# A change to a kernel

A Trainium2 kernel in raw Bass. Each change is traced through the code before it is run; then its result is given, and at the end why.

## The inputs

From the reference program:

~~~python
kernel_name = 'mk_gnn_preln_d1_gnn_r8_5683ff'
_drawn_inputs = setup_inputs
def setup_inputs(seed: int=0):
    np.random.seed(seed)
    _w = jnp.asarray
    def _rec_inputs():
        import jax
        import jax.numpy as jnp
        _gk = jax.random.key(seed)
        x = -8.776e-05 + 1 * jax.random.normal(jax.random.fold_in(_gk, 1), (1250, 512), jnp.float32)
        src = jax.random.randint(jax.random.fold_in(_gk, 2), (40000,), 0, 1250, jnp.int32)
        dst = jnp.minimum((1250 * jax.random.uniform(jax.random.fold_in(_gk, 3), (40000,)) ** 2.0).astype(jnp.int32), 9999)
        _o = jnp.argsort(dst, stable=True)
        src = src[_o]
        dst = dst[_o]
        return (x, src, dst)
    x, src, dst = _rec_inputs()
    def _L0_gnn_setup():
        import jax, jax.numpy as jnp
        import numpy as np
        N_NODES = 1250
        N_EDGES = 20000
        D_FEAT = 512
        OUT_CH = 512
        key = jax.random.key(seed)
        k1, k2, k3, k4 = jax.random.split(key, 4)
        x = jax.random.normal(k1, (N_NODES, D_FEAT), dtype=jnp.float32)
        edge_index = jax.random.randint(k2, (N_EDGES, 2), 0, N_NODES, dtype=jnp.int64)
        W = jax.random.normal(k3, (OUT_CH, 2 * D_FEAT), dtype=jnp.float32) / np.sqrt(2 * D_FEAT)
        b = jax.random.normal(k4, (OUT_CH,), dtype=jnp.float32) * 0.01
        return {'x': x, 'edge_index': edge_index, 'num_local_nodes': N_NODES, 'W': W, 'b': b}
    _L0_gnn_all = _L0_gnn_setup()
    _L0_gnn_in = {k: v for k, v in _L0_gnn_all.items() if k in ('W', 'b')}
    del _L0_gnn_all
    return {'x': x, 'src': src, 'dst': dst, 'L0_gnn_W': _L0_gnn_in['W'], 'L0_gnn_b': _L0_gnn_in['b']}
def setup_inputs(seed=0):
    import zlib
    import numpy as np
    out = dict(_drawn_inputs(seed))
    spreads = {}
    factors = {'L0_gnn_b': 4.142}
    for name, (base, spread) in spreads.items():
        noise = np.random.default_rng([zlib.crc32(name.encode()), seed]).standard_normal(out[name].shape)
        drawn = base * np.exp(spread * noise) if base else spread * noise
        out[name] = jnp.asarray(drawn.astype(out[name].dtype))
    for name, factor in factors.items():
        out[name] = (out[name] * factor).astype(out[name].dtype)
    return out
~~~

## The kernel

This version passes the check below. Lines that stand in the diff are not repeated here, as marked.

~~~python
from contextlib import ExitStack
import concourse.bass as bass
from concourse import mybir
ALU = mybir.AluOpType
ACT = mybir.ActivationFunctionType
F32 = mybir.dt.float32
F16 = mybir.dt.float16
BF16 = mybir.dt.bfloat16
I32 = mybir.dt.int32
P = 128
EPS = 1e-5
GROUP = 2
def bass_gnn_edge_messages(nc, x, src, dst, wt, bias, out):
    N, D = x.shape
    (E,) = src.shape
    KC = D // P
    NB = -(-N // P)
    LAST = N - (NB - 1) * P
    EP = max(p for p in range(1, P + 1) if E % p == 0)
    EC = E // EP
    GS = GROUP * P
# ... lines 22 to 33 stand in the diff
        def sem(name):
            return ctx.enter_context(nc.semaphore(name))
        bank = [ctx.enter_context(nc.psum_tensor(f"bank{i}", [P, 512], F32)) for i in range(8)]
        acc = sb("acc", [P, NB, D], F32)
        w_sb = sb("w_sb", [P, 2 * KC, D], F32)
        b_sb = sb("b_sb", [P, D], F32)
        iota1 = sb("iota1", [P, P], F32)
        iota16 = sb("iota16", [P, NT], F16)
        pcol = sb("pcol", [P, 1], F32)
# ... lines 43 to 49 stand in the diff
        tmp_i = sb("tmp_i", [EP, EC], I32)
# ... lines 51 to 64 stand in the diff
        ngr = sb("ngr", [P, NB], F32)
# ... lines 66 to 72 stand in the diff
        std = sb("std", [P, NB], F32)
        rstd = sb("rstd", [P, NB], F32)
        nmr = sb("nmr", [P, NB], F32)
        h = sb("h", [P, 2, D], F32)
        hT = sb("hT", [P, 2, D], F32)
        v_out = sb("v_out", [P, 2, D], F32)
# ... lines 79 to 147 stand in the diff
            sp.dma_start(out[(NB - 1) * P:N, :], acc[0:LAST, NB - 1, :]).then_inc(out_stored, 16)
            sp.wait_ge(out_stored, 32)
        @block.gpsimd
        def _(pool):
            nc.gpsimd.memset(acc[:, NB - 1, :], 0.0).then_inc(rest_zero, 1)
            nc.gpsimd.iota(iota1[:], pattern=[[1, P]], base=1, channel_multiplier=0,
                           allow_small_or_imprecise_dtypes=True).then_inc(consts, 1)
            nc.gpsimd.iota(pcol[:], pattern=[[1, 1]], base=1, channel_multiplier=1,
                           allow_small_or_imprecise_dtypes=True).then_inc(consts, 1)
            nc.gpsimd.iota(iota16[:], pattern=[[1, NT]], base=0, channel_multiplier=0,
# ... lines 158 to 163 stand in the diff
                                        ALU.subtract).then_inc(u_rest, 1)
# ... lines 165 to 182 stand in the diff
            def link(ins):
# ... lines 184 to 198 stand in the diff
                last = nc.vector.tensor_scalar(in_blk[:, b, :], blk_f[:], float(b), None, ALU.is_equal,
# ... lines 200 to 217 stand in the diff
            link(nc.vector.tensor_scalar(ngr_i[:], tot_i[:], GS.bit_length() - 1, None, ALU.arith_shift_right))
            link(nc.vector.tensor_copy(ngr[:], ngr_i[:]))
            link(nc.vector.tensor_tensor_scan(g_end[:], ones[:, 0:NB], ngr[:], 0.0, ALU.mult, ALU.add))
            link(nc.vector.tensor_tensor(g_start[:], g_end[:], ngr[:], ALU.subtract))
            link(nc.vector.tensor_scalar(off[:], g_start[:], float(GS), -1.0, ALU.mult, ALU.add))
            link(nc.vector.tensor_tensor(off[0:EP, :], off[0:EP, :], ps_cnt[0:EP, 0:NB], ALU.add))
            for b in range(NB):
# ... lines 225 to 230 stand in the diff
            link(nc.vector.tensor_copy(pos_i[:], pos[:]))
            nc.vector.tensor_scalar(pos_hi_i[:], pos_i[:], 7, None, ALU.arith_shift_right)
# ... lines 233 to 417 stand in the diff
    from concourse.bass_utils import run_bass_kernel_spmd
    nc = bacc.Bacc("TRN2", target_bir_lowering=False, num_devices=1)
    laid = {
        "x": np.ascontiguousarray(inputs["x"]),
        "src": np.ascontiguousarray(inputs["src"]),
        "dst": np.ascontiguousarray(inputs["dst"]),
        "wt": np.ascontiguousarray(np.asarray(inputs["L0_gnn_W"]).T),
        "bias": np.ascontiguousarray(inputs["L0_gnn_b"]),
    }
    args = {k: nc.dram_tensor(f"in_{k}", a.shape, mybir.dt.from_np(a.dtype), kind="ExternalInput").ap()
            for k, a in laid.items()}
    out = nc.dram_tensor("out_0", laid["x"].shape, F32, kind="ExternalOutput").ap()
    bass_gnn_edge_messages(nc, args["x"], args["src"], args["dst"], args["wt"], args["bias"], out)
    r = run_bass_kernel_spmd(nc, [{f"in_{k}": a for k, a in laid.items()}], core_ids=[0])
    return r.results[0]["out_0"]
~~~

## The check

Each version is built for the chip and then run in the instruction-level simulator with its race detector on. The run must end, and the outputs must be finite and agree with the reference within bounds. A version can fail by a data race, a semaphore race, a deadlock, NaN or inf, wrong values, a read of memory that it has not written, or a refusal by the build. The simulator fills memory that was never written with NaN and refuses most reads of bytes that still belong to an earlier tile.

## Change 1, to the kernel above

~~~diff
--- before.py
+++ after.py
@@ -22,12 +22,21 @@
     NG = (E + NB * (GS - 1)) // GS
     NT = NG * GROUP
     assert NT <= 512 and EC % NB == 0 and D == 512
-    PR = 8
-    CPB = EC // NB
+    B = 8
+    BATCHES = EC // B
+    EARLY = 2
+    PAIRS = (NB - EARLY) // 2
+    BPT = BATCHES // PAIRS
+    FIRST = BPT // 4 * 2
     R = 8
-    R4 = 4
+    FROM_DRAM = (3, 7)
+    SPREAD = [j for j in range(R) if j not in FROM_DRAM]
+    RA = len(SPREAD)
+    M4, U3 = 4, 3
     TURNS = NT // R
+    assert (NB - EARLY) % 2 == 0 and BATCHES % PAIRS == 0 and BPT % 2 == 0 and RA % (2 * U3) == 0
     v_rows = nc.dram_tensor("v_rows", [N, D], F32, kind="Internal").ap()
+    u_rows = nc.dram_tensor("u_rows", [N, D], F32, kind="Internal").ap()
     with ExitStack() as ctx:
         def sb(name, shape, dt):
             return ctx.enter_context(nc.sbuf_tensor(name, shape, dt))
@@ -43,7 +52,9 @@
         ident = sb("ident", [P, P], F32)
         earlier = sb("earlier", [P, P], F32)
         ones = sb("ones", [P, 512], F32)
-        group_no = sb("group_no", [1, NG], F32)
+        zeros = sb("zeros", [EP, P], F16)
+        iota_b = sb("iota_b", [P, P, B], F16)
+        group_no = sb("group_no", [P, NG], F32)
         eps_col = sb("eps_col", [P, 1], F32)
         src_i = sb("src_i", [EP, EC], I32)
         dst_i = sb("dst_i", [EP, EC], I32)
@@ -51,14 +62,14 @@
         blk_i = sb("blk_i", [EP, EC], I32)
         blk_f = sb("blk_f", [EP, EC], F32)
         node1 = sb("node1", [EP, EC], F32)
-        dst_f = sb("dst_f", [EP, EC], F32)
+        dst_h = sb("dst_h", [EP, EC], F16)
         in_blk = sb("in_blk", [EP, NB, EC], F32)
         cnt = sb("cnt", [EP, NB], F32)
         running = sb("running", [EP, NB, EC], F32)
         pos = sb("pos", [EP, EC], F32)
         pos_i = sb("pos_i", [EP, EC], I32)
         pos_hi_i = sb("pos_hi_i", [EP, EC], I32)
-        pos_lo = sb("pos_lo", [EP, EC], F32)
+        pos_lo = sb("pos_lo", [EP, EC], F16)
         pos_hi = sb("pos_hi", [EP, EC], F32)
         tot_i = sb("tot_i", [P, NB], I32)
         ngr_i = sb("ngr_i", [P, NB], I32)
@@ -66,7 +77,7 @@
         g_end = sb("g_end", [P, NB], F32)
         g_start = sb("g_start", [P, NB], F32)
         off = sb("off", [P, NB], F32)
-        gb_f = sb("gb_f", [1, NG], F32)
+        gb_f = sb("gb_f", [P, NG], F32)
         gb_i = sb("gb_i", [1, NG], I32)
         stats = sb("stats", [P, NB, 6], F32)
         mv = sb("mv", [P, NB, 2], F32)
@@ -79,69 +90,104 @@
         u_f = sb("u_f", [P, 2, D], F32)
         u_r = sb("u_r", [P, 2, D], F32)
         u3 = sb("u3", [P, 3, NB, D], BF16)
-        hot_lo_d = sb("hot_lo_d", [EP, PR, P], F16)
-        hot_lo_s = sb("hot_lo_s", [EP, PR, P], F16)
-        hot_hi = sb("hot_hi", [EP, PR, NT], F16)
+        hot_lo = sb("hot_lo", [EP, 2, P, B], F16)
+        hot_lo_d = sb("hot_lo_d", [EP, 2, P, B], F16)
+        hot_lo_s = sb("hot_lo_s", [EP, 2, B, P], F16)
+        hot_hi = sb("hot_hi", [EP, 2, B, NT], F16)
         slot_dst = sb("slot_dst", [P, NT + R], I32)
+        slot_src = sb("slot_src", [P, NT + R], I32)
         slot_node1 = sb("slot_node1", [P, NT], F32)
+        node0 = sb("node0", [P, NT], F32)
         window = sb("window", [P, R], I32)
+        window_u = sb("window_u", [P, len(FROM_DRAM)], I32)
         v_t = sb("v_t", [P, R, D], F32)
         hot = sb("hot", [P, R, P], F32)
-        hotT = sb("hotT", [P, R4, P], BF16)
-        pre = sb("pre", [P, R4, D], F32)
-        msg = sb("msg", [P, R4, D], F32)
+        hotT = sb("hotT", [P, U3, P], BF16)
+        pre = sb("pre", [P, RA, D], F32)
+        msg = sb("msg", [P, M4, D], F32)
         place_d, place_s = bank[0], bank[1]
         ps_hT, ps_u, ps_v, ps_cnt = bank[2], bank[3], bank[4], bank[5]
-        ps_exp = [bank[i] for i in (0, 1, 2, 3)]
+        ps_spread = [bank[i] for i in (0, 1, 2)]
         ps_hotT = [bank[i] for i in (4, 5)]
         ps_agg = [bank[i] for i in (6, 7)]
-        src_in, dst_in, x_in, w_in, b_in = (sem(n) for n in ("src_in", "dst_in", "x_in", "w_in", "b_in"))
+        src_in, dst_in, w_in, b_in = (sem(n) for n in ("src_in", "dst_in", "w_in", "b_in"))
+        x_in = [sem(f"x_in{i}") for i in range(2)]
         rest_zero = sem("rest_zero")
         consts = sem("consts")
         masks = sem("masks")
         dve_step = sem("dve_step")
-        counted = sem("counted")
-        summed = sem("summed")
+        counted, summed = sem("counted"), sem("summed")
         mv_ready, std_ready, norm_ready = sem("mv_ready"), sem("std_ready"), sem("norm_ready")
         h_ready, hT_done, hT_ready = sem("h_ready"), sem("hT_done"), sem("hT_ready")
         u_done, v_done = sem("u_done"), sem("v_done")
         u_biased, u_hi, u_rest, u_mid, u_low = (sem(n) for n in ("u_biased", "u_hi", "u_rest", "u_mid", "u_low"))
         v_copied = sem("v_copied")
         v_stored = [sem(f"v_stored{i}") for i in range(2)]
-        operands, placed = sem("operands"), sem("placed")
-        tables, nodes_ready = sem("tables"), sem("nodes_ready")
+        u_stored = [sem(f"u_stored{i}") for i in range(2)]
+        room = sem("room")
+        lo_ready, operands_d, operands_s = sem("lo_ready"), sem("operands_d"), sem("operands_s")
+        tables, nodes_ready, src_table = sem("tables"), sem("nodes_ready"), sem("src_table")
         groups_ready = sem("groups_ready")
         window_ready = sem("window_ready")
         v_landed = [sem(f"v_landed{i}") for i in range(R)]
+        uv_landed = [sem(f"uv_landed{i}") for i in range(len(FROM_DRAM))]
         hot_ready, hotT_done, hotT_ready = sem("hot_ready"), sem("hotT_done"), sem("hotT_ready")
         spread, pre_ready, msg_ready = sem("spread"), sem("pre_ready"), sem("msg_ready")
         slot_free = sem("slot_free")
         gathers_let = sem("gathers_let")
         summed_tiles, added = sem("summed_tiles"), sem("added")
         out_stored = sem("out_stored")
-        def turns(eng, body, first, last_rest):
+        def tile(i, j):
+            return i * R + j
+        def nth_spread(i, j):
+            return (i + j // R) * RA + SPREAD.index(j % R)
+        def is_spread(j):
+            return j % R in SPREAD
+        def exists(i, j):
+            return not isinstance(i, int) or 0 <= tile(i, j) < NT
+        def at_least(i, j, n):
+            return not isinstance(i, int) or tile(i, j) >= n
+        def turns(eng, step, steps):
             for j in range(R):
-                body(j, j, 0)
+                step(0, j)
             with eng.Fori(1, TURNS) as i:
                 for j in range(R):
-                    body(i * R + j, j, i)
-            for k in range(TURNS * R, last_rest):
-                body(k, k % R, k // R)
+                    step(i, j)
+            for k in range(TURNS * R, steps):
+                step(k // R, k % R)
+        def is_block(g):
+            return not isinstance(g, int) or g < NB
+        def prepare_turns(eng, block_work, batch, ahead=False):
+            def turn(o):
+                for par in range(2):
+                    own = range(FIRST) if par == 0 else range(FIRST, BPT)
+                    if ahead:
+                        block_work(o * 2 + EARLY + par, par, o)
+                    for m in own:
+                        batch(o * BPT + m, m % 2)
+                        if m == own[1] and not ahead:
+                            block_work(o * 2 + EARLY + par, par, o)
+            with eng.Fori(0, PAIRS - 1) as o:
+                turn(o)
+            turn(PAIRS - 1)
         block = ctx.enter_context(nc.Block())
         @block.sync
         def _(sp):
+            sp.dma_start(acc[:, 0:EARLY, :], x[0:EARLY * P, :].rearrange("(b p) d -> p b d", p=P)).then_inc(x_in[0], 16)
             sp.dma_start(src_i[:], src.rearrange("(p c) -> p c", p=EP)).then_inc(src_in, 16)
+            sp.dma_start(w_sb[:], wt.rearrange("(c p) o -> p c o", p=P)).then_inc(w_in, 16)
+            sp.dma_start(acc[:, EARLY:NB - 1, :],
+                         x[EARLY * P:(NB - 1) * P, :].rearrange("(b p) d -> p b d", p=P)).then_inc(x_in[1], 16)
+            sp.wait_ge(rest_zero, 1)
+            sp.dma_start(acc[0:LAST, NB - 1, :], x[(NB - 1) * P:N, :]).then_inc(x_in[1], 16)
             sp.dma_start(dst_i[:], dst.rearrange("(p c) -> p c", p=EP)).then_inc(dst_in, 16)
-            sp.dma_start(acc[:, 0:NB - 1, :],
-                         x[0:(NB - 1) * P, :].rearrange("(b p) d -> p b d", p=P)).then_inc(x_in, 16)
-            sp.wait_ge(rest_zero, 1)
-            sp.dma_start(acc[0:LAST, NB - 1, :], x[(NB - 1) * P:N, :]).then_inc(x_in, 16)
-            sp.dma_start(w_sb[:], wt.rearrange("(c p) o -> p c o", p=P)).then_inc(w_in, 16)
             sp.dma_start(b_sb[:], bias.rearrange("(a d) -> a d", a=1).to_broadcast([P, D])).then_inc(b_in, 16)
             for g in range(NB):
                 rows = P if g < NB - 1 else LAST
                 sp.wait_ge(v_copied, g + 1)
                 sp.dma_start(v_rows[g * P:g * P + rows, :], v_out[0:rows, g % 2, :]).then_inc(v_stored[g % 2], 16)
+                sp.wait_ge(u_biased, g + 1)
+                sp.dma_start(u_rows[g * P:g * P + rows, :], u_f[0:rows, g % 2, :]).then_inc(u_stored[g % 2], 16)
             sp.wait_ge(added, NG)
             sp.dma_start(out[0:(NB - 1) * P, :].rearrange("(b p) d -> p b d", p=P),
                          acc[:, 0:NB - 1, :]).then_inc(out_stored, 16)
@@ -158,6 +204,9 @@
                            allow_small_or_imprecise_dtypes=True).then_inc(consts, 1)
             nc.gpsimd.iota(group_no[:], pattern=[[1, NG]], base=0, channel_multiplier=0,
                            allow_small_or_imprecise_dtypes=True).then_inc(consts, 1)
+            nc.gpsimd.iota(iota_b[:], pattern=[[1, P], [0, B]], base=0, channel_multiplier=0,
+                           allow_small_or_imprecise_dtypes=True).then_inc(consts, 1)
+            nc.gpsimd.memset(zeros[:], 0.0).then_inc(consts, 1)
             for g in range(NB):
                 pool.wait_ge(u_hi, g + 1)
                 nc.gpsimd.tensor_tensor(u_r[:, g % 2, :], u_f[:, g % 2, :], u3[:, 0, g, :],
@@ -165,18 +214,32 @@
                 pool.wait_ge(u_mid, g + 1)
                 nc.gpsimd.tensor_tensor(u3[:, 2, g, :], u_r[:, g % 2, :], u3[:, 1, g, :],
                                         ALU.subtract).then_inc(u_low, 1)
-            pool.wait_ge(v_stored[0], 16 * -(-NB // 2))
-            pool.wait_ge(v_stored[1], 16 * (NB // 2))
+            for par in range(2):
+                pool.wait_ge(v_stored[par], 16 * ((NB + 1 - par) // 2))
+                pool.wait_ge(u_stored[par], 16 * ((NB + 1 - par) // 2))
             pool.wait_ge(window_ready, 1)
-            def gather(t, j, i):
-                if not (isinstance(t, int) and t < R):
-                    pool.wait_ge(slot_free, t - R + 1)
+            def step(i, j):
+                if exists(i, j):
+                    if at_least(i, j, R):
+                        pool.wait_ge(slot_free, tile(i, j) - R + 1)
+                        pool.sem_inc(gathers_let, 1)
+                    nc.gpsimd.indirect_dma_start(
+                        out=v_t[:, j, :], out_offset=None, in_=v_rows,
+                        in_offset=bass.IndirectOffsetOnAxis(ap=window[:, j:j + 1], axis=0),
+                    ).then_inc(v_landed[j], 16)
+                if not is_spread(j - 3) and exists(i, j - 3) and at_least(i, j - 3, 0):
+                    jj = (j - 3) % R
+                    n = FROM_DRAM.index(jj)
+                    if not at_least(i, j - 3, R):
+                        pool.wait_ge(window_ready, 2)
+                    pool.wait_ge(v_landed[jj], 16 * (i + (j - 3) // R + 1))
                     pool.sem_inc(gathers_let, 1)
-                nc.gpsimd.indirect_dma_start(
-                    out=v_t[:, j, :], out_offset=None, in_=v_rows,
-                    in_offset=bass.IndirectOffsetOnAxis(ap=window[:, j:j + 1], axis=0),
-                ).then_inc(v_landed[j], 16)
-            turns(pool, gather, 0, NT)
+                    nc.gpsimd.indirect_dma_start(
+                        out=v_t[:, jj, :], out_offset=None, in_=u_rows,
+                        in_offset=bass.IndirectOffsetOnAxis(ap=window_u[:, n:n + 1], axis=0),
+                        compute_op=ALU.add,
+                    ).then_inc(uv_landed[n], 16)
+            turns(pool, step, NT + 3)
         @block.vector
         def _(dve):
             chain = [0]
@@ -184,15 +247,34 @@
                 chain[0] += 1
                 ins.then_inc(dve_step, 1)
                 dve.wait_ge(dve_step, chain[0])
+            def statistics(first, last, part):
+                dve.wait_ge(x_in[part], 16 if part == 0 else 32)
+                for b in range(first, last):
+                    rows = P if b < NB - 1 else LAST
+                    ins = nc.vector.bn_stats(stats[0:rows, b, :], acc[0:rows, b, :])
+                link(ins)
+                for b in range(first, last):
+                    rows = P if b < NB - 1 else LAST
+                    ins = nc.vector.bn_aggr(mv[0:rows, b, :], stats[0:rows, b, :])
+                ins.then_inc(mv_ready, 1)
+            def norms(first, last, part):
+                dve.wait_ge(std_ready, part + 1)
+                link(nc.vector.reciprocal(rstd[:, first:last], std[:, first:last]))
+                nc.vector.scalar_tensor_tensor(nmr[:, first:last], mv[:, first:last, 0], -1.0, rstd[:, first:last],
+                                               ALU.mult, ALU.mult).then_inc(norm_ready, 1)
             nc.vector.memset(ones[:], 1.0)
             nc.vector.memset(eps_col[:], EPS)
+            nc.vector.memset(mv[:, NB - 1, :], 0.0)
             nc.vector.memset(slot_dst[:, NT:NT + R], 0)
-            dve.wait_ge(consts, 4)
+            nc.vector.memset(slot_src[:, NT:NT + R], 0)
+            dve.wait_ge(consts, 5)
             nc.vector.tensor_scalar(ident[:], iota1[:], pcol[:], None, ALU.is_equal)
             nc.vector.tensor_scalar(earlier[:], iota1[:], pcol[:], None, ALU.is_gt).then_inc(masks, 1)
+            statistics(0, EARLY, 0)
             dve.wait_ge(src_in, 16)
             nc.vector.tensor_scalar(blk_i[:], src_i[:], 7, None, ALU.arith_shift_right)
             link(nc.vector.tensor_scalar(tmp_i[:], src_i[:], P - 1, None, ALU.bitwise_and))
+            norms(0, EARLY, 0)
             nc.vector.tensor_scalar(node1[:], tmp_i[:], 1.0, None, ALU.add)
             link(nc.vector.tensor_copy(blk_f[:], blk_i[:]))
             for b in range(NB):
@@ -200,18 +282,14 @@
                                                ALU.add, accum_out=cnt[:, b:b + 1])
             last.then_inc(counted, 1)
             dve.wait_ge(dst_in, 16)
-            nc.vector.tensor_copy(dst_f[:], dst_i[:])
-            dve.wait_ge(x_in, 32)
-            for b in range(NB):
-                rows = P if b < NB - 1 else LAST
-                last = nc.vector.bn_stats(stats[0:rows, b, :], acc[0:rows, b, :])
-            link(last)
-            nc.vector.memset(mv[:, NB - 1, :], 0.0)
-            link(nc.vector.bn_aggr(mv[:, 0, :], stats[:, 0, :]))
-            for b in range(1, NB):
-                rows = P if b < NB - 1 else LAST
-                last = nc.vector.bn_aggr(mv[0:rows, b, :], stats[0:rows, b, :])
-            last.then_inc(mv_ready, 1)
+            nc.vector.tensor_copy(dst_h[:], dst_i[:])
+            dve.wait_ge(b_in, 16)
+            def bias_u(g, par, o):
+                dve.wait_ge(u_done, g + 1)
+                if o is not None:
+                    dve.wait_ge(u_low, g - 1)
+                    dve.wait_ge(u_stored[par], 16 * (o + 1))
+                nc.vector.tensor_tensor(u_f[:, par, :], ps_u[:], b_sb[:], ALU.add).then_inc(u_biased, 1)
             dve.wait_ge(counted, 1)
             dve.wait_ge(summed, 1)
             link(nc.vector.tensor_scalar(tot_i[:], ps_cnt[:, 16:16 + NB], float(GS - 1), None, ALU.add))
@@ -225,6 +303,7 @@
                 last = nc.vector.tensor_tensor_scan(running[:, b, :], ones[0:EP, 0:EC], in_blk[:, b, :],
                                                     off[0:EP, b:b + 1], ALU.mult, ALU.add)
             link(last)
+            bias_u(0, 0, None)
             link(nc.vector.tensor_tensor(running[:], running[:], in_blk[:], ALU.mult))
             link(nc.vector.tensor_reduce(pos[:], running[:].rearrange("p b c -> p c b"),
                                          mybir.AxisListType.X, ALU.add))
@@ -233,185 +312,223 @@
             link(nc.vector.tensor_scalar(tmp_i[:], pos_i[:], P - 1, None, ALU.bitwise_and))
             nc.vector.tensor_copy(pos_hi[:], pos_hi_i[:])
             link(nc.vector.tensor_copy(pos_lo[:], tmp_i[:]))
-            link(nc.vector.tensor_scalar(gb_f[:], group_no[:], g_end[0:1, 0:1], None, ALU.is_ge))
+            bias_u(1, 1, None)
+            statistics(EARLY, NB, 1)
+            link(nc.vector.tensor_scalar(gb_f[:], group_no[:], g_end[:, 0:1], None, ALU.is_ge))
             for b in range(1, NB - 1):
-                link(nc.vector.scalar_tensor_tensor(gb_f[:], group_no[:], g_end[0:1, b:b + 1], gb_f[:],
+                link(nc.vector.scalar_tensor_tensor(gb_f[:], group_no[:], g_end[:, b:b + 1], gb_f[:],
                                                     ALU.is_ge, ALU.add))
-            nc.vector.tensor_copy(gb_i[:], gb_f[:]).then_inc(groups_ready, 1)
-            dve.wait_ge(std_ready, 1)
-            link(nc.vector.reciprocal(rstd[:], std[:]))
-            nc.vector.scalar_tensor_tensor(nmr[:], mv[:, :, 0], -1.0, rstd[:], ALU.mult,
-                                           ALU.mult).then_inc(norm_ready, 1)
-            def place(c, j, g):
-                if not (isinstance(c, int) and c < PR):
-                    dve.wait_ge(placed, c - PR + 1)
-                cc = bass.ds(c, 1)
-                nc.vector.tensor_scalar(hot_hi[:, j % PR, :], iota16[0:EP, :], pos_hi[:, cc], None, ALU.is_equal)
-                nc.vector.tensor_scalar(hot_lo_d[:, j % PR, :], iota16[0:EP, 0:P], pos_lo[:, cc], dst_f[:, cc],
-                                        ALU.is_equal, ALU.mult)
-                nc.vector.tensor_scalar(hot_lo_s[:, j % PR, :], iota16[0:EP, 0:P], pos_lo[:, cc], node1[:, cc],
-                                        ALU.is_equal, ALU.mult).then_inc(operands, 1)
-            dve.wait_ge(b_in, 16)
-            def prepare(g, par, first):
-                for j in range(CPB):
-                    place(g * CPB + j, j, g)
-                    if j == CPB - 1:
-                        dve.wait_ge(u_done, g + 1)
-                        if not first:
-                            dve.wait_ge(u_low, g - 1)
-                        nc.vector.tensor_tensor(u_f[:, par, :], ps_u[:], b_sb[:], ALU.add).then_inc(u_biased, 1)
-            prepare(0, 0, True)
-            prepare(1, 1, True)
-            with dve.Fori(1, NB // 2) as g2:
-                prepare(g2 * 2, 0, False)
-                prepare(g2 * 2 + 1, 1, False)
-            dve.wait_ge(placed, EC)
+            nc.vector.tensor_copy(gb_i[:], gb_f[0:1, :]).then_inc(groups_ready, 1)
+            norms(EARLY, NB, 1)
+            def batch(m, par):
+                dve.wait_ge(room, m + 1)
+                cols = bass.ds(m * B, B)
+                def over_slots(t):
+                    return t[:, cols].rearrange("p (a c) -> p a c", a=1).to_broadcast([EP, P, B])
+                nc.vector.tensor_tensor(hot_lo[:, par], iota_b[0:EP], over_slots(pos_lo),
+                                        ALU.is_equal).then_inc(lo_ready, 1)
+                for c in range(B):
+                    nc.vector.tensor_scalar(hot_hi[:, par, c, :], iota16[0:EP, :], pos_hi[:, bass.ds(m * B + c, 1)],
+                                            None, ALU.is_equal)
+                dve.wait_ge(lo_ready, m + 1)
+                nc.vector.tensor_tensor(hot_lo_d[:, par], hot_lo[:, par], over_slots(dst_h),
+                                        ALU.mult).then_inc(operands_d, 1)
+            prepare_turns(dve, bias_u, batch)
+            dve.wait_ge(room, BATCHES + 2)
             nc.vector.tensor_copy(slot_dst[:, 0:NT], place_d[:, 0:NT]).then_inc(tables, 1)
             nc.vector.tensor_copy(slot_node1[:], place_s[:, 0:NT]).then_inc(nodes_ready, 1)
             dve.wait_ge(nodes_ready, 1)
-            def one_hot(t, j):
-                if not (isinstance(t, int) and t < R):
-                    dve.wait_ge(summed_tiles, t - R + 1)
-                nc.vector.tensor_scalar(hot[:, j % R, :], iota1[:], slot_node1[:, bass.ds(t, 1)], None,
+            link(nc.vector.tensor_scalar(node0[:], slot_node1[:], -1.0, 0.0, ALU.add, ALU.max))
+            nc.vector.scalar_tensor_tensor(
+                slot_src[:, 0:NT].rearrange("p (g t) -> p g t", t=GROUP),
+                gb_f[:].rearrange("p (g a) -> p g a", a=1).to_broadcast([P, NG, GROUP]), float(P),
+                node0[:].rearrange("p (g t) -> p g t", t=GROUP), ALU.mult, ALU.add).then_inc(src_table, 1)
+            def one_hot(i, j):
+                if at_least(i, j, R):
+                    dve.wait_ge(summed_tiles, tile(i, j) - R + 1)
+                nc.vector.tensor_scalar(hot[:, j % R, :], iota1[:], slot_node1[:, bass.ds(tile(i, j), 1)], None,
                                         ALU.is_equal).then_inc(hot_ready, 1)
-            one_hot(0, 0)
-            one_hot(1, 1)
-            def step(k, j, i):
-                static = isinstance(k, int)
-                if not static or k + 2 < NT:
-                    one_hot(k + 2, j + 2)
-                if not static or k < NT:
+            for j in range(3):
+                one_hot(0, j)
+            def step(i, j):
+                if is_spread(j) and exists(i, j):
+                    n = SPREAD.index(j)
                     dve.wait_ge(v_landed[j], 16 * (i + 1))
-                    dve.wait_ge(spread, k + 1)
-                    if not (static and k < R4):
-                        dve.wait_ge(msg_ready, k - R4 + 1)
-                    nc.vector.tensor_tensor(pre[:, j % R4, :], v_t[:, j, :], ps_exp[j % R4][:],
+                    dve.wait_ge(spread, nth_spread(i, j) + 1)
+                    nc.vector.tensor_tensor(pre[:, n, :], v_t[:, j, :], ps_spread[n % U3][:],
                                             ALU.add).then_inc(pre_ready, 1)
-                if j % 2 == 0 and not (static and k < 4):
-                    s = k // 2 - 2 if static else i * (R // 2) + (j // 2 - 2)
-                    dve.wait_ge(summed_tiles, 2 * s + 2)
-                    if not (static and s == 0):
+                if exists(i, j + 3):
+                    one_hot(i, j + 3)
+                if j % GROUP == 0 and at_least(i, j, 2 * GROUP):
+                    s = i * (R // GROUP) + (j // GROUP - 2)
+                    dve.wait_ge(summed_tiles, s * GROUP + GROUP)
+                    if at_least(i, j, 2 * GROUP + 1):
                         dve.wait_ge(added, s)
                     b = dve.value_load(gb_i[0:1, bass.ds(s, 1)], min_val=0, max_val=NB - 1)
                     a = acc[:, bass.ds(b, 1), :].rearrange("p a d -> p (a d)")
-                    nc.vector.tensor_tensor(a, a, ps_agg[(j // 2) % 2][:], ALU.add).then_inc(added, 1)
-            turns(dve, step, 0, NT + 3)
+                    nc.vector.tensor_tensor(a, a, ps_agg[(j // GROUP) % 2][:], ALU.add).then_inc(added, 1)
+            turns(dve, step, NT + 3)
         @block.scalar
         def _(act):
-            act.wait_ge(mv_ready, 1)
-            nc.scalar.activation(std[:], mv[:, :, 1], ACT.Sqrt, bias=eps_col[:]).then_inc(std_ready, 1)
-            act.wait_ge(norm_ready, 1)
             def normalize(g, par):
                 nc.scalar.activation(h[:, par, :], acc[:, bass.ds(g, 1), :].rearrange("p a d -> p (a d)"),
                                      ACT.Relu, bias=nmr[:, bass.ds(g, 1)],
                                      scale=rstd[:, bass.ds(g, 1)]).then_inc(h_ready, 1)
-            for g in range(NB):
-                par = g % 2
-                if g >= 2:
-                    act.wait_ge(hT_done, g - 1)
-                normalize(g, par)
+            def turned_h(g, par):
                 act.wait_ge(hT_done, g + 1)
-                if g >= 2:
-                    act.wait_ge(v_done, g - 1)
                 nc.scalar.copy(hT[:, par, :], ps_hT[:]).then_inc(hT_ready, 1)
+            def parts(g, par, o):
                 act.wait_ge(v_done, g + 1)
-                if g >= 2:
-                    act.wait_ge(v_stored[par], 16 * (g // 2))
+                if o is not None:
+                    act.wait_ge(v_stored[par], 16 * (o + 1))
                 nc.scalar.copy(v_out[:, par, :], ps_v[:]).then_inc(v_copied, 1)
                 act.wait_ge(u_biased, g + 1)
-                nc.scalar.copy(u3[:, 0, g, :], u_f[:, par, :]).then_inc(u_hi, 1)
+                nc.scalar.copy(u3[:, 0, bass.ds(g, 1), :].rearrange("p a d -> p (a d)"),
+                               u_f[:, par, :]).then_inc(u_hi, 1)
                 act.wait_ge(u_rest, g + 1)
-                nc.scalar.copy(u3[:, 1, g, :], u_r[:, par, :]).then_inc(u_mid, 1)
+                nc.scalar.copy(u3[:, 1, bass.ds(g, 1), :].rearrange("p a d -> p (a d)"),
+                               u_r[:, par, :]).then_inc(u_mid, 1)
+            act.wait_ge(mv_ready, 1)
+            nc.scalar.activation(std[:, 0:EARLY], mv[:, 0:EARLY, 1], ACT.Sqrt, bias=eps_col[:]).then_inc(std_ready, 1)
+            act.wait_ge(norm_ready, 1)
+            for g in range(EARLY):
+                normalize(g, g)
+            turned_h(0, 0)
+            turned_h(1, 1)
+            parts(0, 0, None)
+            act.wait_ge(mv_ready, 2)
+            nc.scalar.activation(std[:, EARLY:NB], mv[:, EARLY:NB, 1], ACT.Sqrt,
+                                 bias=eps_col[:]).then_inc(std_ready, 1)
+            parts(1, 1, None)
+            act.wait_ge(norm_ready, 2)
+            normalize(2, 0)
+            turned_h(2, 0)
+            normalize(3, 1)
+            def block_work(g, par, o):
+                parts(g, par, o)
+                if is_block(g + 1):
+                    turned_h(g + 1, 1 - par)
+                if is_block(g + 2):
+                    normalize(g + 2, par)
+            def batch(m, par):
+                act.wait_ge(lo_ready, m + 1)
+                for c in range(B):
+                    ins = nc.scalar.activation(hot_lo_s[:, par, c, :], hot_lo[:, par, :, c], ACT.Copy,
+                                               scale=node1[:, bass.ds(m * B + c, 1)])
+                ins.then_inc(operands_s, 1)
+            prepare_turns(act, block_work, batch)
             act.wait_ge(tables, 1)
             nc.scalar.copy(window[:], slot_dst[:, 0:R]).then_inc(window_ready, 1)
-            def turned(t, j):
-                act.wait_ge(hotT_done, t + 1)
-                if not (isinstance(t, int) and t < R4):
-                    act.wait_ge(spread, t - R4 + 1)
-                nc.scalar.copy(hotT[:, j % R4, :], ps_hotT[j % 2][:, 0:P]).then_inc(hotT_ready, 1)
+            act.wait_ge(src_table, 1)
+            for n, j in enumerate(FROM_DRAM):
+                ins = nc.scalar.copy(window_u[:, n:n + 1], slot_src[:, j:j + 1])
+            ins.then_inc(window_ready, 1)
+            def turned(i, j):
+                n = SPREAD.index(j % R)
+                act.wait_ge(hotT_done, nth_spread(i, j) + 1)
+                nc.scalar.copy(hotT[:, n % U3, :], ps_hotT[n % 2][:, 0:P]).then_inc(hotT_ready, 1)
             turned(0, 0)
-            def step(k, j, i):
-                static = isinstance(k, int)
-                if not static or k + 1 < NT:
-                    turned(k + 1, j + 1)
-                act.wait_ge(pre_ready, k + 1)
-                if not (static and k < R4):
-                    act.wait_ge(summed_tiles, k - R4 + 1)
-                nc.scalar.activation(msg[:, j % R4, :], pre[:, j % R4, :], ACT.Relu).then_inc(msg_ready, 1)
-                nc.scalar.copy(window[:, j:j + 1], slot_dst[:, bass.ds(k + R, 1)]).then_inc(slot_free, 1)
-            turns(act, step, 0, NT)
+            def step(i, j):
+                if is_spread(j + 1) and exists(i, j + 1):
+                    turned(i, j + 1)
+                if is_spread(j):
+                    act.wait_ge(pre_ready, nth_spread(i, j) + 1)
+                    taken = pre[:, SPREAD.index(j), :]
+                else:
+                    act.wait_ge(uv_landed[FROM_DRAM.index(j)], 16 * (i + 1))
+                    taken = v_t[:, j, :]
+                if at_least(i, j, M4):
+                    act.wait_ge(summed_tiles, tile(i, j) - M4 + 1)
+                nc.scalar.activation(msg[:, j % M4, :], taken, ACT.Relu).then_inc(msg_ready, 1)
+                if not is_spread(j):
+                    n = FROM_DRAM.index(j)
+                    nc.scalar.copy(window_u[:, n:n + 1], slot_src[:, bass.ds(tile(i, j) + R, 1)])
+                nc.scalar.copy(window[:, j:j + 1], slot_dst[:, bass.ds(tile(i, j) + R, 1)]).then_inc(slot_free, 1)
+            turns(act, step, NT)
         @block.tensor
         def _(pe):
-            pe.wait_ge(masks, 1)
-            pe.wait_ge(counted, 1)
-            nc.tensor.matmul(ps_cnt[0:EP, 0:NB], earlier[0:EP, 0:EP], cnt[:], start=True, stop=True)
-            nc.tensor.matmul(ps_cnt[:, 16:16 + NB], ones[0:EP, 0:P], cnt[:], start=True, stop=True).then_inc(summed, 1)
-            pe.wait_ge(w_in, 16)
-            def place(c, j, start, stop):
-                pe.wait_ge(operands, c + 1)
-                nc.tensor.matmul(place_d[:, 0:NT], hot_lo_d[:, j % PR, :], hot_hi[:, j % PR, :],
-                                 start=start, stop=stop)
-                nc.tensor.matmul(place_s[:, 0:NT], hot_lo_s[:, j % PR, :], hot_hi[:, j % PR, :],
-                                 start=start, stop=stop).then_inc(placed, 1)
-            for g in range(NB):
-                par = g % 2
+            def turn_h(g, par):
                 pe.wait_ge(h_ready, g + 1)
-                if g >= 1:
-                    pe.wait_ge(hT_ready, g)
                 for c in range(KC):
                     last = nc.tensor.transpose(ps_hT[:, c * P:(c + 1) * P], h[:, par, c * P:(c + 1) * P], ident[:])
                 last.then_inc(hT_done, 1)
-                for j in range(CPB // 2):
-                    place(g * CPB + j, j, g == 0 and j == 0, False)
+            def product(g, par, o):
                 pe.wait_ge(hT_ready, g + 1)
-                if g >= 1:
+                if not (isinstance(g, int) and g == 0):
                     pe.wait_ge(u_biased, g)
-                    pe.wait_ge(v_copied, g)
                 for c in range(KC):
                     last = nc.tensor.matmul(ps_u[:], hT[:, par, c * P:(c + 1) * P], w_sb[:, c, :],
                                             start=(c == 0), stop=(c == KC - 1))
                 last.then_inc(u_done, 1)
+                if not (isinstance(g, int) and g == 0):
+                    pe.wait_ge(v_copied, g)
                 for c in range(KC):
                     last = nc.tensor.matmul(ps_v[:], hT[:, par, c * P:(c + 1) * P], w_sb[:, KC + c, :],
                                             start=(c == 0), stop=(c == KC - 1))
                 last.then_inc(v_done, 1)
-                for j in range(CPB // 2, CPB):
-                    place(g * CPB + j, j, False, g == NB - 1 and j == CPB - 1)
+            pe.sem_inc(room, 2)
+            pe.wait_ge(masks, 1)
+            turn_h(0, 0)
+            pe.wait_ge(hT_ready, 1)
+            turn_h(1, 1)
+            pe.wait_ge(w_in, 16)
+            product(0, 0, None)
+            pe.wait_ge(counted, 1)
+            nc.tensor.matmul(ps_cnt[0:EP, 0:NB], earlier[0:EP, 0:EP], cnt[:], start=True, stop=True)
+            nc.tensor.matmul(ps_cnt[:, 16:16 + NB], ones[0:EP, 0:P], cnt[:], start=True, stop=True).then_inc(summed, 1)
+            product(1, 1, None)
+            turn_h(2, 0)
+            pe.wait_ge(consts, 6)
+            for table in (place_d, place_s):
+                nc.tensor.matmul(table[:, 0:NT], zeros[:], iota16[0:EP, :], start=True, stop=False,
+                                 skip_group_check=True)
+            def block_work(g, par, o):
+                product(g, par, o)
+                if is_block(g + 1):
+                    turn_h(g + 1, 1 - par)
+            def batch(m, par):
+                pe.wait_ge(operands_d, m + 1)
+                pe.wait_ge(operands_s, m + 1)
+                for c in range(B):
+                    end = isinstance(m, int) and m == BATCHES - 1 and c == B - 1
+                    nc.tensor.matmul(place_d[:, 0:NT], hot_lo_d[:, par, :, c], hot_hi[:, par, c, :],
+                                     start=False, stop=end, skip_group_check=True)
+                    last = nc.tensor.matmul(place_s[:, 0:NT], hot_lo_s[:, par, c, :], hot_hi[:, par, c, :],
+                                            start=False, stop=end, skip_group_check=True)
+                last.then_inc(room, 1)
+            prepare_turns(pe, block_work, batch, ahead=True)
             pe.wait_ge(nodes_ready, 1)
             pe.wait_ge(groups_ready, 1)
             pe.wait_ge(u_low, NB)
-            def turn(t, j):
-                pe.wait_ge(hot_ready, t + 1)
-                if not (isinstance(t, int) and t < 2):
-                    pe.wait_ge(hotT_ready, t - 1)
-                nc.tensor.transpose(ps_hotT[j % 2][:, 0:P], hot[:, j % R, :], ident[:]).then_inc(hotT_done, 1)
-            turn(0, 0)
-            cur = [None]
-            def step(k, j, i):
-                static = isinstance(k, int)
-                if not static or k + 1 < NT:
-                    turn(k + 1, j + 1)
-                if not static or k < NT:
-                    pe.wait_ge(hotT_ready, k + 1)
-                    if not (static and k < R4):
-                        pe.wait_ge(pre_ready, k - R4 + 1)
-                    if j % 2 == 0:
-                        s = k // 2 if static else i * (R // 2) + j // 2
-                        cur[0] = pe.value_load(gb_i[0:1, bass.ds(s, 1)], min_val=0, max_val=NB - 1)
-                    for part in range(3):
-                        last = nc.tensor.matmul(ps_exp[j % R4][:], hotT[:, j % R4, :],
-                                                u3[:, part, bass.ds(cur[0], 1), :].rearrange("p a d -> p (a d)"),
-                                                start=(part == 0), stop=(part == 2))
-                    last.then_inc(spread, 1)
-                if not (static and k < 2):
-                    t, jj = k - 2, (j - 2) % R
-                    pe.wait_ge(msg_ready, t + 1)
-                    if jj % 2 == 0 and not (static and t < 4):
-                        s = t // 2 if static else i * (R // 2) + (j // 2 - 1)
-                        pe.wait_ge(added, s - 1)
-                    nc.tensor.matmul(ps_agg[(jj // 2) % 2][:], hot[:, jj, :], msg[:, jj % R4, :],
-                                     start=(jj % 2 == 0), stop=(jj % 2 == 1)).then_inc(summed_tiles, 1)
-            turns(pe, step, 0, NT + 2)
+            group_block = [None]
+            def turn_hot(i, j):
+                n = SPREAD.index(j % R)
+                pe.wait_ge(hot_ready, tile(i, j) + 1)
+                nc.tensor.transpose(ps_hotT[n % 2][:, 0:P], hot[:, j % R, :], ident[:]).then_inc(hotT_done, 1)
+            turn_hot(0, 0)
+            turn_hot(0, 1)
+            def step(i, j):
+                if exists(i, j):
+                    if j % GROUP == 0:
+                        group_block[0] = pe.value_load(gb_i[0:1, bass.ds(i * (R // GROUP) + j // GROUP, 1)],
+                                                       min_val=0, max_val=NB - 1)
+                    if is_spread(j):
+                        n = SPREAD.index(j)
+                        pe.wait_ge(hotT_ready, nth_spread(i, j) + 1)
+                        for part in range(3):
+                            last = nc.tensor.matmul(
+                                ps_spread[n % U3][:], hotT[:, n % U3, :],
+                                u3[:, part, bass.ds(group_block[0], 1), :].rearrange("p a d -> p (a d)"),
+                                start=(part == 0), stop=(part == 2))
+                        last.then_inc(spread, 1)
+                if is_spread(j + 2) and exists(i, j + 2):
+                    turn_hot(i, j + 2)
+                if at_least(i, j, 2):
+                    t = (j - 2) % R
+                    pe.wait_ge(msg_ready, tile(i, j) - 1)
+                    nc.tensor.matmul(ps_agg[(t // GROUP) % 2][:], hot[:, t, :], msg[:, t % M4, :],
+                                     start=(t % GROUP == 0), stop=(t % GROUP == GROUP - 1)).then_inc(summed_tiles, 1)
+            turns(pe, step, NT + 2)
 def kernel(**inputs):
     import numpy as np
     import concourse.bacc as bacc
~~~

### Trace

1. Inventory, in diff order.
- Constants: B=8, EARLY=2, FROM_DRAM=(3,7), M4=4, U3=3; new DRAM `u_rows`.
- SBUF: `zeros`, `iota_b`, wide `group_no`/`gb_f`, fp16 `dst_h`/`pos_lo`, `hot_lo*`, `slot_src`, `node0`, `window_u`, rings `pre` (6), `hotT` (3), `msg` (4).
- PSUM: `ps_spread` on banks 0-2, `ps_hotT` 4-5, `ps_agg` 6-7.
- Semaphores: `x_in` pair, `u_stored`, `room`, `lo_ready`, `operands_d/s`, `src_table`, `uv_landed`.
- Helpers: `turns` rewritten, `prepare_turns` new.
- Sync: loads reordered, u stores added.
- Pool: two constants added; an accumulating gather for tiles 3 and 7 of each turn.
- Vector: statistics split in two, batched placement, `slot_src`, new step.
- Scalar: `hot_lo_s` built there, new step.
- Tensor: zero-seeded tables, new step; the waits on `pre_ready` and `added` are gone.

2. Numbers: NB=10, LAST=98, EP=125, EC=320, NG=(40000+2550)//256=166, NT=332, TURNS=41, BATCHES=40, PAIRS=4, BPT=10, FIRST=4, RA=6. The asserts hold. The static tail starts at tile 328 (i=41, j=0).

3. Does SBUF fit? In bytes: acc 20480, w_sb 16384, b_sb 2048; iota1, iota16, ident, earlier 2200; ones 2048, zeros 256, iota_b 2048, group_no 664; six edge arrays 7680, dst_h 640; in_blk and running 25600; pos group 5760; gb 1328; h, hT, v_out, u_f, u_r 20480; u3 30720; hot_lo three 12288, hot_hi 10624; slot tables 5376; v_t 16384, hot 4096, hotT 768, pre 12288, msg 8192. That is 208352, plus about 770 of small tiles: near 209120. The Trainium skill's SBUF page gives about 208 KiB usable, 212992. It fits by under 4 KiB, with room for modest padding.

4. Startup deadlock? DVE `statistics(0, EARLY, 0)` needs only `x_in[0]`. ACT gives std_ready 1, DVE norm_ready 1, ACT h_ready 2. PE turns block 0, waits hT_ready 1, turns block 1, runs product 0, then waits `counted` and gives `summed`. DVE `bias_u(0)` has u_done 1, so product 1 passes u_biased 1. ACT `parts(0)` gives v_copied 1. `statistics(EARLY, NB, 1)` gives mv_ready 2, which ACT awaits after parts(0). No cycle.

5. Block trips. g=2: PE product needs hT_ready 3, u_biased 2, v_copied 2; all are given before the loop. g=3: hT_ready 4 comes from ACT `turned_h(3)` after batch 1, and PE runs batches 0-3 ahead of product 3. DVE reuses u_f[par] after `u_low` g-1 and `u_stored` 16*(o+1), exactly g-2's store. The last trip is o=3, g=9; `is_block` drops 10. Pool's final waits are 80 on all four store semaphores. These trips balance.

6. Batches. `room` starts at 2, so DVE batch m waits for PE batch m-2, which itself waited `operands_s`; hence hot_lo and hot_lo_s are free too. The zero matmuls with `start=True` write finite zeros over the columns and set the bits, so `start=False` adds. `consts` 6 covers zeros, iota_b and iota16. dst up to 1249 is exact in fp16. Batch 39 is static, so `end` is reached. Nothing is lost here.

7. The accumulating gather. For tile 7, step j=2 of the next turn gives v_landed[7] ≥ 16*i, right for turn i-1. The DMA page warns that accumulates beside another access lose data; `pool.wait_ge(v_landed[jj], ...)` puts the first landing before it, and ACT reads after `uv_landed`. `window_u` is rewritten after uv_landed and before `slot_free`, which the next v gather waits for. Tail: tile 331's u gather is issued at step 334 (j=6), inside NT+3. `slot_src` stays at or below 1249; empty slots take 0 through `ALU.max`.

8. Is `ps_spread[n % U3]` safe without the `pre_ready` wait on PE? Spread s needs hotT_ready s+1; ACT makes that copy after taking pre_ready for s-3, so DVE has read the bank. `ps_hotT` is covered by the spread matmul of s-2 waiting hotT_ready. `pre` is covered through slot_free, the gather and v_landed.

9. Is `ps_agg` safe without `pe.wait_ge(added, s - 1)`? Tile t=2g starts group g in the bank of group g-2. DVE adds group g-2 at its step 2g = t. Within that step the order is `pre` (inc `pre_ready`), `one_hot(i, j + 3)`, then the add. So msg_ready for t, which rests on pre_ready for t, does not cover the add.

10. What else does PE wait for before that matmul? At PE step t+2, `turn_hot(i, j + 2)` transposes tile t+4 and waits `hot_ready` t+5. DVE makes that hot at step t+1, after the add of step t. t+4 is even and FROM_DRAM is odd, so it is always a spread tile. Middle trip, t=4: turn_hot(8) waits hot_ready 9, from DVE step 5, after the add of group 0 at step 4. The steady state is ordered.

11. Last trips. The guard is `if is_spread(j + 2) and exists(i, j + 2)`. At PE step 330 (i=41, j=2), tile 332 does not exist, so no turn_hot is issued. The step waits only hotT_ready for tile 330 and msg_ready ≥ 329. Tile 330's hot was made at DVE step 327, and ACT copies it at the start of step 329, before waiting pre_ready for 329. msg_ready 329 rests on pre of tile 328, ahead of DVE's add at step 328. Then `nc.tensor.matmul(ps_agg[(t // GROUP) % 2][:], ...)`, t=0 in the turn, writes bank 6 with `start=True`, while DVE's add of group 162 reads bank 6 (j=0).

12. Could another path close it? DVE after pre(328) still has one_hot(331), a value_load and the add; ACT needs one activation before PE goes. No `added` wait stands on PE, no gather of a later tile depends on it, and ACT's `summed_tiles` wait looks at PE only. Step 332 repeats it: tile 330 writes bank 7, bound only by pre(330), while DVE step 330 adds group 163 from bank 7. The PSUM page counts a TensorE write against a VectorE read in one bank and quadrant as a collision, with no arbitration.

13. The remaining tail: tile 331's hot (DVE step 328) is ordered before its sum by pre_ready of 330 through ACT. Out stores wait `added` NG=166; DVE's last add is at step 334, s=165, inside NT+3.

14. Weighing: layout, placement, gathers and the main loop balance. The fault is the drained tail, where the removed `added` wait was replaced by a hot_ready wait that the last two groups do not get. It is unordered on every schedule, so the forecast is a data race on banks 6 and 7 between PE's summing matmul and DVE's add.

Verdict before the run: it fails with a data race (chance of passing: 15 in 100).

### Result

The version failed with a data race.

~~~text
PsumBankConflict: PSUM bank conflict (core 0): PE WRITE(bank6) and the earlier DVE READ(bank6) both use PSUM bank 6, partitions 0-31, and nothing orders them: the earlier instruction is DVE instruction #1236 and engine PE is only synchronized with DVE instructions through #1234.
Prior Instruction I-1583 : DVE TensorTensor out=[dt.float32@acc_set:R[DVE_tmp_1588][[5120, 128], [1, 512]]] in=[dt.float32@acc_set:R[DVE_tmp_1588][[5120, 128], [1, 512]], dt.float32@bank6_set:[[512, 128], [1, 512]]] op=AluOpType.add  update:S[added]++1
Current Instruction I-3648 :  PE Matmult wait:S[msg_ready]>=329 out=[dt.float32@bank6_set:[[512, 128], [1, 512]]] in=[dt.float32@msg_set:[[2048, 128], [1, 512]], dt.float32@hot_set:[[1024, 128], [1, 128]]] start_tensor_calc=True stop_tensor_calc=False tile_size=(128, 128) tile_position=(0, 0)  update:S[summed_tiles]++1
~~~

## Trying a fix

Step 11 found it. The PE write with `S[msg_ready]>=329` is tile 328's sum at step 330; DVE #1236 is group 162's add from bank 6, while PE is synchronized only through #1234. PE needs its `added` wait back before each group's first sum.

~~~diff
--- before.py
+++ after.py
@@ -527,4 +527,6 @@
                     t = (j - 2) % R
                     pe.wait_ge(msg_ready, tile(i, j) - 1)
+                    if t % GROUP == 0 and at_least(i, j, 2 * GROUP + 2):
+                        pe.wait_ge(added, i * (R // GROUP) + (j // GROUP - 2))
                     nc.tensor.matmul(ps_agg[(t // GROUP) % 2][:], hot[:, t, :], msg[:, t % M4, :],
                                      start=(t % GROUP == 0), stop=(t % GROUP == GROUP - 1)).then_inc(summed_tiles, 1)
~~~

At step 330 the new wait is `added` >= 163, which group 162's add supplies; at step 332 it is 164, so bank 7 is closed too. The first wait, at step 6, asks for 1. The new risk is a cycle, but DVE's add at step t needs only sums through t-3 and the spread of t, all issued before PE step t+2. A fault hidden in the last tiles or wrong values remain possible, though the other tail counts balance. Chance of passing: 90 in 100.

The patched version passed the check.

The run confirms that the repeated turns and the drained tail pass the check with the wait; it was not run on a chip. The patch cures the fault: in the loop the wait repeats what `hot_ready` implies. "before each group's first sum" is too wide, since just the last two starts lacked cover. "needs only sums through t-3 and the spread of t" is false: spread tiles also wait for `v_landed`.

## Why change 1 failed

The deciding rule is the Trainium skill's PSUM page: a TensorE write and a VectorE read on one bank and quadrant at the same time collide without arbitration. Before the change, `pe.wait_ge(added, s - 1)` ahead of a group's first sum kept them apart, in the tail as in the loop. A chip could return wrong sums with an error status (not run).

The trace in hindsight. Steps 9 to 11 decided it.

Step 7 is false in "empty slots take 0 through `ALU.max`", said of `slot_src`: `node0` becomes 0, while `slot_src` becomes gb*128, at most 1152. The bound 9*128 + 97 = 1249 stands.

Step 12's second race, tile 330 on bank 7 against the add of group 163, was never reported by itself; the patched version closes it with `added` >= 164. Step 12 is false in "ACT needs one activation before PE goes": at step 330 PE first waits `hotT_ready` for tile 330, so ACT also rewrites `window` and copies `hotT`, and PE runs three spread matmuls before the sum. None of these waits for the add, so the race stands. Step 10 calls t=4 a middle trip, but it lies in the static first turn; the order it states holds.

The runs settle the space and startup doubts of steps 3 and 4: the failing version was built and reached the tail, and the patched version ran to its end.

To carry over. When a direct wait is removed because a wait on a later tile's product implies it, check the drained last steps, where the later tile does not exist and its guard skips the wait.
